# A change to a kernel

A Trainium2 kernel in Tile. Each change is traced through the code before it is run; then its result is given, and at the end why.

## The inputs

From the reference program:

~~~python
kernel_name = 'mk_gnn_resnorm_d2_gnn_r32_e9f945'
~~~

The reference program's inputs, by name, type and shape:

~~~text
x: float32 [3125, 128]
src: int32 [100000]
dst: int32 [100000]
edge_attr_16: float32 [100000, 16]
edge_weight: float32 [100000]
node_vec1: float32 [3125, 1]
L0_gnn_w_enc: float32 [128, 128]
L0_gnn_b_enc: float32 [128]
L0_gnn_g_enc: float32 [128]
L0_gnn_be_enc: float32 [128]
L0_gnn_w_time: float32 [32, 1]
L0_gnn_b_time: float32 [32]
L0_gnn_g_time: float32 [32]
L0_gnn_be_time: float32 [32]
L0_gnn_wm: float32 [2, 160, 320]
L0_gnn_bm: float32 [2, 160]
L0_gnn_gm: float32 [2, 160]
L0_gnn_bem: float32 [2, 160]
L0_gnn_wu: float32 [2, 160, 320]
L0_gnn_bu: float32 [2, 160]
L0_gnn_gu: float32 [2, 160]
L0_gnn_beu: float32 [2, 160]
L0_gnn_wg: float32 [2, 1, 160]
L0_gnn_bg: float32 [2, 1]
L0_gnn_w_out: float32 [128, 160]
L0_gnn_b_out: float32 [128]
L1_gnn_Wl: float32 [3, 128, 128]
L1_gnn_bl: float32 [3, 128]
L1_gnn_Wr: float32 [3, 128, 128]
L1_gnn_br: float32 [3, 128]
L1_gnn_We: float32 [3, 16, 128]
L1_gnn_att_w: float32 [3, 4, 32]
L1_gnn_bias: float32 [3, 128]
L1_gnn_gamma: float32 [3, 128]
L1_gnn_beta: float32 [3, 128]
L1_gnn_Wf: float32 [128, 128]
L1_gnn_bf: float32 [128]
~~~

## The kernel

This version passes the check below. Parts that the changes do not touch are left out, as marked.

~~~python
from contextlib import ExitStack, contextmanager
import numpy as np
import concourse.bass as bass
import concourse.tile as tile
from concourse import mybir
from concourse._compat import with_exitstack
F32 = mybir.dt.float32
BF = mybir.dt.bfloat16
I32 = mybir.dt.int32
AF = mybir.ActivationFunctionType
OP = mybir.AluOpType
AX = mybir.AxisListType
ET = mybir.EngineType
ds = bass.ds
N = 3125
K = 25
KD = K + 1
P = 125
ND = KD * P
E = 100000
EP = E + 128
J = 806
JM = 798
G = 6
NG, NGM = (J + G - 1) // G, JM // G
NHG, NHM = (J + 2) // 3, JM // 3
NB = 7
H = 128
D = 160
TD = 32
NH = 4
CH = 32
W1 = H + NH
SB = 3 * D
CG = 3
T = CG * G
AH0, AH1 = 8, 4
NEG = -1.0e30
PAD = 200.0
def chunk_times(chunks):
# ... lines 41 to 49 stand in the diff
    scat = {(g, i): at[g] + 6 + i * pace[g] / 6 for g in at for i in range(6)}
    add = {(g, i): scat[g, i] + pace[g] / 2 for g, i in scat}
    assert list(add.values()) == sorted(add.values())
    return b, at, scat, add
CHUNKS = [(g, g + CG - 1) for g in range(0, NGM - 4, CG)] + [(NGM - 4, NGM - 3), (NGM - 2,) * 2, (NGM - 1,) * 2]
TAIL = [(NGM, NG - 1)]
TAKES = [(1, 3, 9, 11), (1, 3, 9, 11, 17, 19), (1,)]
BANKS = (2, 2, 1)
def spaced(wanted, row, gap):
    starts = []
    for w in wanted:
        s = max(w, starts[-1] + gap if starts else 0)
        while any(sum(s + h - o in TAKES[row] for o in starts) >= BANKS[row] for h in TAKES[row]):
            s += 1
        starts.append(s)
    return starts
def points(summed, row):
    wanted, n = [], 0
    for d in range(K):
        tiles = min(JM, JM * ((d + 1) / K) ** 0.5 + 3)
        while summed(n) < tiles:
            n += 1
        wanted.append(n)
        if d in (10, 18):
            wanted.append(n + 4)
    starts = spaced(wanted, row, 1 if row == 2 else 5)
    return [(s, summed(s)) for s in starts]
ADDS = sorted(chunk_times(CHUNKS)[3].values())
POINTS = [points(lambda n: min(JM, 3 * (n - 3)), r) for r in range(2)]
POINTS.append(points(lambda n: sum(t < 6 * n for t in ADDS), 2))
def point_bounds():
    a = np.full((128, 3), -1.0, np.float32)
    for r, pts in enumerate(POINTS):
        assert len(pts) <= 128
        a[128 - len(pts):, r] = [j for _, j in pts]
    return a
V0 = [("b_enc", 128), ("g_enc", 128), ("be_enc", 128),
      ("w_time", 32), ("b_time", 32), ("g_time", 32), ("be_time", 32)]
for _l in range(2):
    V0 += [(f"{n}{_l}", D) for n in ("gm", "bem", "gu", "beu")]
NVB = sum(n for _, n in V0)
for _l in range(2):
    V0 += [(f"{n}{_l}", D) for n in ("bm", "bu")]
V0 += [("bg", 2), ("b_out", 128)]
V1 = []
for _i in range(3):
    V1 += [(f"{n}{_i}", 128) for n in ("bl", "br", "att")]
V1 += [("bf", 128)]
def offsets(v):
    o, d = 0, {}
    for n, s in v:
        d[n] = (o, s)
        o += s
    return d, o
O0, NV0 = offsets(V0)
O1, NV1 = offsets(V1)
def rows_bcast(ap, parts, offset, n):
    return bass.AP(tensor=ap.tensor, offset=ap.offset + offset, ap=[[0, parts], [1, n]])
@with_exitstack
def gnn_kernel(ctx: ExitStack, tc: tile.TileContext, x, src, dst, wgt, attr, nodev, bounds,
               vec0, vec1, cols1, w_enc, wm, wu, wg, w_out, wlr, we, wf, out):
    nc = tc.nc
    V, S, PE, PO = nc.vector, nc.scalar, nc.tensor, nc.gpsimd
    cp = ctx.enter_context(tc.tile_pool(name="consts", bufs=1))
    ctx.enter_context(tc.manual_schedule())
    cur = {}
    class Scratch:
        def tile(self, *a, **k):
            return cur["pool"].tile(*a, **k)
    @contextmanager
    def scratch(name):
        with tc.tile_pool(name=name, bufs=2, reuse_waits="tile") as p:
            old, cur["pool"] = cur.get("pool"), p
            yield p
            cur["pool"] = old
    sw = Scratch()
    def psum(name):
        return tc.tile_pool(name=name, bufs=1, space=bass.MemoryType.PSUM)
    def C(name, shape, dt=F32, pool=None):
        return (pool or cp).tile(shape, dt, name=name)
# ... lines 130 to 266 left out
    def at(a, q):
# ... lines 268 to 345 left out
    def branches(*pair):
# ... lines 347 to 349 left out
        def yes():
            with g as br:
                box.append(br)
# ... lines 353 to 482 left out
    with psum("pe0") as ps:
# ... lines 484 to 549 left out
        def t0(g):
# ... lines 551 to 590 left out
        pipe(NG3, [t0, t1, t2, t3, t4], {1: pre_points})
# ... lines 592 to 646 left out
    def tile_masks():
        c4 = sw.tile([128, 4, NB], F32, name="ends", bufs=1)
        for q, o in enumerate((128, 255, 127, 256)):
            nc.sync.dma_start(c4[:, q], bass.AP(tensor=keyrow.tensor, offset=keyrow.offset + o,
                                                ap=[[128, 128], [128 * 128, NB], [1, 1]]))
        t = sw.tile([128, 5, NB], F32, name="tmask", bufs=1)
        V.tensor_tensor(t[:, 0], c4[:, 0], c4[:, 2], op=OP.is_equal)
        V.tensor_copy(t[:, 1], t[:, 0])
        V.tensor_tensor(t[:, 3], c4[:, 1], c4[:, 3], op=OP.is_equal)
        V.tensor_tensor(t[:, 4], c4[:, 0], c4[:, 1], op=OP.is_equal)
# ... lines 657 to 661 left out
    def split_hops(key, d, full, view):
        def a(p, q):
            S.activation(at(view[:, :, 0], q(ET.Activation)), full(p), AF.Copy)
        def b(p, q):
            r = d["r", p] = sw.tile([P, D], F32, name="spl" + key)[:, :view.shape[-1]]
            V.tensor_tensor(r, full(p), at(view[:, :, 0], q(ET.DVE)), op=OP.subtract)
        def c(p, q):
            S.activation(at(view[:, :, 1], q(ET.Activation)), d["r", p], AF.Copy)
        def e(p, q):
            k = q(ET.DVE)
            V.tensor_tensor(at(view[:, :, 2], k), d.pop(("r", p)), at(view[:, :, 1], k), op=OP.subtract)
        return [a, b, c, e]
    def update_hops(l, ps):
# ... lines 675 to 679 left out
        def h0(p, q):
            k = q(ET.DVE)
            c = at(csw, k)
            if l == 0:
                t = sw.tile([P, 2], F32, name="pc0")
                ac = at(acc, k)
# ... lines 686 to 691 left out
            S.activation(hm[:, :D], at(hs, q(ET.Activation)), AF.Copy)
            m = sw.tile([P, D], F32, name="pm")
            V.scalar_tensor_tensor(m, v(f"bem{l}"), c[:, 1:2], at(acc, k)[:, :D], op0=OP.mult, op1=OP.add)
# ... lines 695 to 732 left out
        def h9(p, q):
            k = q(ET.DVE)
            hn = d["hn", p] = sw.tile([P, D], F32, name="phn", bufs=2)
            V.scalar_tensor_tensor(hn, d.pop(("z", p)), at(gate[:, l].unsqueeze(2), k), d.pop(("h", p))[:, :D],
# ... lines 737 to 742 left out
        def h11(p, q):
# ... lines 744 to 750 left out
            if l == 0:
                S.activation(at(hb, q(ET.Activation)), hn, AF.Copy)
        hops = [h0, h1, h2, h3, h4, h6, h7, h8, h9, h10, h11]
        if l == 0:
# ... lines 755 to 760 left out
            def h13(p, q):
# ... lines 762 to 767 left out
                S.activation(at(gate[:, 1].unsqueeze(2), q(ET.Activation)), t[:P, 2 * D:2 * D + 1], AF.Copy)
# ... lines 769 to 800 left out
        def g8(p, q):
# ... lines 802 to 804 left out
            S.activation(at(ha[:, :, :H], q(ET.Activation)), o, AF.Copy)
# ... lines 806 to 823 left out
    def edge_pass0(l):
# ... lines 825 to 889 left out
            scp[n] = ps.tile([P, 3, D + 2], F32, name="sc", bufs=2)
# ... lines 891 to 932 left out
        if l == 0:
# ... lines 934 to 951 left out
            for u in range(2 * NB):
                extra.setdefault(NHM - AH + u // 2, []).append(lambda u=u: pre_attr(u))
# ... lines 954 to 964 left out
        def steps(lo, hi, main):
# ... lines 966 to 1011 left out
        pts.rest(steps(0, NHM, True))
        left = nc.values_load(lt_i[l:l + 1, 0:1], min_val=0, max_val=1)
        with tc.If(left == 1):
            steps(NHM, NHG, False)
# ... lines 1016 to 1027 left out
    negs = C("negs", [1, 2 * NH * (T + 1)], pool=l1)
    V.memset(negs, NEG)
    vr1 = [C(f"vs{q}", [128, G, W1], pool=l1) for q in range(3)]
    def edge_pass1(li):
        AH = AH1
        with scratch(f"ew1{li}"), psum(f"pe1{li}") as ps:
# ... lines 1034 to 1051 left out
            def zmm(g, i):
                if i == 0:
                    zb[g] = []
                if i % 3 == 0:
                    zb[g].append(ps.tile([128, 3, W1], F32, name="z", bufs=3))
# ... lines 1057 to 1062 left out
            def score(g, b):
                c, s = part[g]
                n = len(tiles(g))
                if b == 0:
                    if s == 0:
                        AL[c] = sw.tile([128, NH * T], F32, name="AL", bufs=3)
# ... lines 1069 to 1077 left out
            def score_sum(g):
# ... lines 1079 to 1081 left out
                q = sw.tile([128, NH, G], F32, name="rs")
# ... lines 1083 to 1087 left out
            def nt(c):
                g0, g1 = span[c]
                return min(J, (g1 + 1) * G) - g0 * G
            def heads(a, c):
                return a[:, :NH * nt(c)].rearrange("p (h t) -> p h t", h=NH)
            def c_load(c):
# ... lines 1094 to 1096 left out
                for hd in range(NH):
                    nc.sync.dma_start(pn[hd * t:(hd + 1) * t], pens_d[:, j0:j0 + t].rearrange("q t e -> t q e"))
                cr = sw.tile([1, 4, T + 2], F32, name="crt", bufs=3)
                nc.sync.dma_start(cr[:, :, :t + 2], crow[:, j0:j0 + t + 2].unsqueeze(0))
                ch[c] = dict(pn=pn, cr=cr)
            def c_cut(c):
                t = nt(c)
                cr = ch[c]["cr"]
                pr = ch[c]["pr"] = sw.tile([1, 2, NH * (T + 1)], F32, name="pr", bufs=3)
                S.activation(pr.rearrange("p q t -> p (q t)"), negs, AF.Copy)
                S.activation(cut(pr, 0, t)[:, :, :t], cr[:, 3, :t].unsqueeze(1).to_broadcast([1, NH, t]), AF.Copy)
                S.activation(cut(pr, 1, t)[:, :, 1:], cr[:, 2, :t].unsqueeze(1).to_broadcast([1, NH, t]), AF.Copy)
            def cut(a, q, t):
                return a[:, q, :NH * (t + 1)].rearrange("p (h t) -> p h t", h=NH)
            def c0(c):
                R = NH * nt(c)
                d = ch[c]
                if c == len(CHUNKS) - 1:
                    d["mp"] = ps.tile([128, 512], F32, name="z", bufs=3)
                else:
                    d["mp"] = ps.tile([128, 512], F32, name="mc", bufs=1)
                PE.transpose(d["mp"][:R, 0:128], AL[c][:, :R], idf)
            def c1_(c):
                R = NH * nt(c)
                d = ch[c]
                d["L"] = sw.tile([128, 2, 128], F32, name="Lm")
                L = d["L"]
                V.tensor_tensor_scan(L[:R, 1], d["pn"][:R, 0], d["mp"][:R, 0:128], NEG, OP.add, OP.max)
                V.tensor_tensor_scan(L[:R, 0, ::-1], d["pn"][:R, 1, ::-1], L[:R, 1, ::-1], NEG, OP.add, OP.max)
            def c2(c):
                R = NH * nt(c)
                d = ch[c]
                for q, col in ((0, 0), (1, 127)):
                    PE.matmul(d["mp"][0:1, 128 + 128 * q:128 + 128 * q + R], d["L"][:R, 0, col:col + 1],
                              idf[:R, :R], start=True, stop=True)
            def c3(c):
                t = nt(c)
                R = NH * t
                d = ch[c]
                d["rw"] = rw = sw.tile([1, 2, NH * (T + 1)], F32, name="rw")
                d["sc"] = sw.tile([1, 2, NH * (T + 1)], F32, name="sc_")
                S.activation(cut(rw, 0, t)[:, :, t:], negs[:, :NH].unsqueeze(2), AF.Copy)
                S.activation(cut(rw, 0, t)[:, :, :t], d["mp"][0:1, 128:128 + R].rearrange("p (h t) -> p h t", h=NH),
                             AF.Copy)
                S.activation(cut(rw, 1, t)[:, :, 1:], d["mp"][0:1, 256:256 + R].rearrange("p (h t) -> p h t", h=NH),
                             AF.Copy)
                S.activation(cut(rw, 1, t)[:, :, 0:1],
                             negs[:, :NH].unsqueeze(2) if c == 0 else ch["carry"], AF.Copy)
            def c3s(c):
                t = nt(c)
                d = ch[c]
                cr, pr, rw, sc_ = d["cr"], d["pr"], d["rw"], d["sc"]
                cc = d["cc"] = sw.tile([1, 2, NH * T], F32, name="cc")
                W = NH * (t + 1)
                V.tensor_tensor_scan(sc_[:, 0, :W][:, ::-1], pr[:, 0, :W][:, ::-1], rw[:, 0, :W][:, ::-1], NEG,
                                     OP.add, OP.max)
                V.tensor_tensor_scan(sc_[:, 1, :W], pr[:, 1, :W], rw[:, 1, :W], NEG, OP.add, OP.max)
                V.tensor_tensor(heads(cc[:, 0], c), cut(sc_, 0, t)[:, :, 1:],
                                cr[:, 1, 1:t + 1].unsqueeze(1).to_broadcast([1, NH, t]), op=OP.add)
                V.tensor_tensor(heads(cc[:, 1], c), cut(sc_, 1, t)[:, :, :t],
                                cr[:, 1, :t].unsqueeze(1).to_broadcast([1, NH, t]), op=OP.add)
                ch["carry"] = cut(sc_, 1, t)[:, :, t:]
            def c4(c):
                R = NH * nt(c)
                d = ch[c]
                for q in range(2):
                    PE.matmul(d["mp"][:R, 384 + q:385 + q], d["cc"][:, q, :R], ones[0:1, 0:1], start=True, stop=True)
            def c5(c):
                R = NH * nt(c)
                d = ch[c]
                cs = sw.tile([128, 2], F32, name="ccs")
                S.activation(cs[:R], d["mp"][:R, 384:386], AF.Copy)
                L = d["L"]
                V.scalar_tensor_tensor(L[:R, 1], d["pn"][:R, 2], cs[:R, 1:2], L[:R, 0], op0=OP.add, op1=OP.max)
                V.scalar_tensor_tensor(L[:R, 0], d["pn"][:R, 3], cs[:R, 0:1], L[:R, 1], op0=OP.add, op1=OP.max)
            def c6(c):
                R = NH * nt(c)
                d = ch[c]
                PE.transpose(d["mp"][:, 0:R], d["L"][:R, 0], idf[:R, :R])
            def c7(c):
                t = nt(c)
                d = ch[c]
                DM[c] = sw.tile([128, NH * T], F32, name="DM", bufs=3)
                m = heads(d["mp"], c)
                V.tensor_tensor(heads(DM[c], c), heads(AL.pop(c), c), m, op=OP.subtract)
                f = d["f"] = sw.tile([1, NH], F32, name="ff1")
                V.tensor_tensor(f.unsqueeze(2), cut(d["rw"], 1, t)[:, :, 0:1], m[0:1, :, 0:1], op=OP.subtract)
                V.tensor_scalar(f, f, 0.0, None, op0=OP.min)
                S.activation(f, f, AF.Exp)
                V.tensor_scalar(f, f, -1.0, d["cr"][:, 0, 0:1], op0=OP.add, op1=OP.mult)
            def c9(c):
                g0 = span[c][0]
                PE.matmul(sct(g0)[:, 3 * W1:3 * W1 + NH], sb[g0][0:1, 0, :], ch[c]["f"], start=True, stop=True)
            def c10(c):
                g0 = span[c][0]
                ch.pop(c)
                k = kreg(ET.DVE, g0 * G)
                f = scp[g0][0][:, 3 * W1:3 * W1 + NH]
                a = ac1[:, ds(k, 1), :H].rearrange("p k (h c) -> p (k h) c", c=CH)
                V.scalar_tensor_tensor(a, f.unsqueeze(2).to_broadcast([P, NH, CH]), 1.0, a, op0=OP.add, op1=OP.mult)
                a = ac1[:, ds(k, 1), H:]
                V.scalar_tensor_tensor(a, f.unsqueeze(1), 1.0, a, op0=OP.add, op1=OP.mult)
            def prob(g):
                c, s = part[g]
                n = len(tiles(g))
                v = vr1[g % 3]
                S.activation(v[:, :n, H:].rearrange("p t h -> p h t"), heads(DM[c], c)[:, :, s * G:s * G + n], AF.Exp)
            def weigh(g):
                n = len(tiles(g))
                v = vr1[g % 3]
                (PO if g >= NGM - 6 and g % 2 else V).tensor_tensor(
                    v[:, :n, :H].rearrange("p t (h c) -> p t h c", c=CH),
                    gt.pop(g)[:, :n, :H].rearrange("p t (h c) -> p t h c", c=CH),
                    v[:, :n, H:].unsqueeze(3).to_broadcast([128, n, NH, CH]), op=OP.mult)
            def strans(g):
                n = len(tiles(g))
                sp = ps.tile([128, G, 128], BF, name="sp", bufs=1)
                o = oh.pop(g)
                for i in range(n):
                    PE.transpose(sp[:, i, :], o[:, i, :], idb)
                sb[g] = sw.tile([128, G, P], F32, name="S1", bufs=3)
                S.activation(sb[g][:, :n], sp[:, :n, :P], AF.Copy)
            def sct(g):
                t = ps.tile([P, 3 * W1 + NH], F32, name="sc", bufs=2)
                scp.setdefault(g, []).append(t)
                return t
            def scatter(g, i):
                if i == 3 or (i == 0 and g not in scp):
                    sct(g)
                PE.matmul(scp[g][-1][:, i % 3 * W1:(i % 3 + 1) * W1], sb[g][:, i, :], vr1[g % 3][:, i, :],
                          start=True, stop=True)
            def add(g, i):
                a = ac1[:, ds(kreg(ET.DVE, g * G + i), 1), :]
                V.tensor_tensor(a, scp[g][i // 3][:, i % 3 * W1:(i % 3 + 1) * W1].unsqueeze(1), a, op=OP.add)
            o_ = {}
            def p0(p, q):
                k = q(ET.DVE)
                rd = sw.tile([P, NH], F32, name="rd")
                ac = at(ac1, k)
                V.tensor_scalar(rd, ac[:, H:], 1e-16, None, op0=OP.add)
                V.reciprocal(rd, rd)
                o_[p] = sw.tile([P, NH, CH], F32, name="o1")
                V.tensor_tensor(o_[p], ac[:, :H].rearrange("p (h c) -> p h c", c=CH),
                                rd.unsqueeze(2).to_broadcast([P, NH, CH]), op=OP.mult)
            def p1(p, q):
                t = ps.tile([128, P], F32, name="ms", bufs=1)
                PE.transpose(t, o_[p].rearrange("p h c -> p (h c)"), idf[:P, :P])
                o_[p] = t
            def p2(p, q):
                S.activation(at(oT.rearrange("f (k p) -> f k p", p=P), q(ET.Activation)), o_.pop(p), AF.Identity,
                             bias=c1[:, 3 * li:3 * li + 1])
            def p3(p, q):
                k = q(ET.DVE)
                V.bn_stats(at(bst, k), at(oT.rearrange("f (k p) -> f k p", p=P), k))
            hops = [p0, p1, p2, p3]
            pts = Points(2, hops, [s for s, _ in POINTS[2]], tile_of(2))
            part = {g: (c, g - g0) for c, (g0, g1) in enumerate(CHUNKS + TAIL) for g in range(g0, g1 + 1)}
            span = CHUNKS + TAIL
            def stream(chunks, main):
                ev = []
                def emit(t, order, f, *a):
                    ev.append((t, order, len(ev), f, a))
                lo, hi = chunks[0][0], chunks[-1][1] + 1
                b, weights, scat, adds = chunk_times(chunks)
# ... lines 1261 to 1269 stand in the diff
                    if g >= lo + AH:
                        emit(6 * (g - AH), 0, gather, g)
                        emit(6 * (g - AH), 0, rows, g)
                    if g > lo:
                        emit(6 * (g - 1), 0, onehot, g)
                    emit(weights[g], 5, prob, g)
                    emit(weights[g], 5, strans, g)
                    emit(weights[g] + 3, 7, weigh, g)
                    for i in range(len(tiles(g))):
                        emit(6 * g + i, 3, zmm, g, i)
                        emit(scat[g, i], 4, scatter, g, i)
                        emit(adds[g, i], 8, add, g, i)
                    emit(6 * g + 3, 9, score, g, 0)
                    emit(6 * g + 6, 6, score, g, 1)
                    emit(6 * g + 6, 6, score_sum, g)
                last = int(max(adds.values())) // 6 + 1
                if main:
                    for s in range(last + 1):
                        emit(6 * s, 0.5, pts.step, s)
                for g in range(lo, min(lo + AH, hi)):
                    gather(g)
                    rows(g)
                onehot(lo)
                for _, _, _, f, a in sorted(ev, key=lambda e: e[:3]):
                    f(*a)
                return last + 1
            pts.rest(stream(CHUNKS, True))
            left = nc.values_load(lt_i[2:3, 0:1], min_val=0, max_val=1)
            with tc.If(left == 1):
                stream(TAIL, False)
                every = Points(2, hops, [2 * k for k in range(K)], lambda engine, p: p)
                every.rest(0)
            regs.clear()
    def node_update1(i):
        with scratch(f"nw1{i}"), psum(f"pn1{i}") as ps:
            if i < 2:
                PO.memset(acc, 0.0)
            mu = sw.tile([128, 6], F32, name="mu")
            V.bn_aggr(mu[:, 0:2], bst[:, :K])
            S.activation(mu[:, 2:3], mu[:, 1:2], AF.Sqrt, bias=eps)
            V.reciprocal(mu[:, 2:3], mu[:, 2:3])
            V.tensor_tensor(mu[:, 3:4], mu[:, 2:3], c1[:, 3 * i + 1:3 * i + 2], op=OP.mult)
            V.tensor_scalar(mu[:, 4:5], mu[:, 0:1], mu[:, 3:4], -1.0, op0=OP.mult, op1=OP.mult)
            V.tensor_tensor(mu[:, 5:6], mu[:, 4:5], c1[:, 3 * i + 2:3 * i + 3], op=OP.add)
            d = {}
            def cols(g):
                return oT[:, 3 * P * g:min(N, 3 * P * (g + 1))]
            def n0(g):
                S.activation(cols(g), cols(g), AF.Identity, scale=mu[:, 3:4], bias=mu[:, 5:6])
            def n1(g):
                V.scalar_tensor_tensor(cols(g), cols(g), 0.02, cols(g), op0=OP.mult, op1=OP.max)
            if i < 2:
                def mm(g, s):
                    p = ps.tile([128, 3, W1], F32, name="tb", bufs=4)
                    for q, k in enumerate(ks(g)):
                        PE.matmul(p[:P, q], oT[:, k * P:(k + 1) * P], wl[i + 1][:, s], start=True, stop=True)
                    d["p", g] = p
                def add(g, s, name):
                    m = len(ks(g))
                    f = d["f", g] = sw.tile([P, 3, W1], F32, name=name, bufs=5)
                    V.tensor_tensor(f[:, :m], d.pop(("p", g))[:P, :m],
                                    blr[i + 1][:P, s].unsqueeze(1).to_broadcast([P, m, W1]), op=OP.add)
                def n2(g):
                    mm(g, 0)
                def n3(g):
                    kk = ks(g)
                    add(g, 0, "fl")
                    (nc.sync if g % 2 else nc.scalar).dma_start(
                        tabL[i + 1].rearrange("(k p) f -> p k f", p=P)[:, kk[0]:kk[0] + len(kk)],
                        d.pop(("f", g))[:, :len(kk)])
                def t0(g):
                    mm(g, 1)
                def t1(g):
                    add(g, 1, "fr")
                def t2(g):
                    kk = ks(g)
                    S.activation(b31v[:, kk[0]:kk[0] + len(kk), 0], d["f", g][:, :len(kk)], AF.Copy)
                def t3(g):
                    kk = ks(g)
                    f = d["f", g][:, :len(kk)]
# ... lines 1350 to 1359 left out
                pipe(NG3, [t0, t1, t2, t3, t4, t5])
# ... lines 1361 to 1467 left out
def layout(i):
# ... lines 1469 to 1473 left out
    for n, s in V0:
        if n in ("bg", "b_out", "w_time") or "_" in n:
            vec0.append(g(n).reshape(-1))
        else:
            vec0.append(g(n[:-1])[int(n[-1])].reshape(-1))
# ... lines 1479 to 1501 left out
~~~

## The check

Each version is built for the chip and then run in the instruction-level simulator with its race detector on. The run must end, and the outputs must be finite and agree with the reference within bounds. A version can fail by a data race, a semaphore race, a deadlock, NaN or inf, wrong values, a read of memory that it has not written, or a refusal by the build. The simulator fills memory that was never written with NaN and refuses most reads of bytes that still belong to an earlier tile. Tile gives a tile its slot at its first write; tiles of one tag take their slots in the order in which the code first writes them, while other ready work may be reordered; a deadlock over slots is found when the kernel is built.

## Change 1, to the kernel above

~~~diff
--- before.py
+++ after.py
@@ -41,9 +41,12 @@
     end = 6 * (chunks[-1][1] + 1)
     b, at, pace = [], {}, {}
     for g0, g1 in chunks:
-        b.append(max(6 * (g1 + 1) + 3, b[-1] + 9 if b and g1 < chunks[-1][1] else 0))
+        late = g1 >= chunks[-1][1] - 4
+        steps = (0, 1, 2, 3, 3, 5, 6, 7, 8) if late else (0, 1, 4, 5, 6, 9, 10, 13, 14)
+        t0 = max(6 * (g1 + 1) + 3, b[-1][-1] + 1 if b and g1 < chunks[-1][1] else 0)
+        b.append([t0 + t for t in steps])
         for g in range(g0, g1 + 1):
-            at[g] = b[-1] + 9
+            at[g] = b[-1][-1] + 1
             if g - 1 in at:
                 at[g] = max(at[g], at[g - 1] + (3 if pace[g - 1] == 3 else 6 if at[g - 1] + 6 < end else 7))
             pace[g] = 6 if at[g] < end else 3
@@ -1261,9 +1264,9 @@
                 for q, cg in enumerate(chunks):
                     c = span.index(cg)
                     emit(6 * cg[0], 1, c_load, c)
-                    emit(b[q] - 6, 1, c_cut, c)
-                    for f, t in ((c0, 0), (c1_, 1), (c2, 2), (c3, 3), (c3s, 3), (c4, 5), (c5, 6), (c6, 7), (c7, 8)):
-                        emit(b[q] + t, 2, f, c)
+                    emit(b[q][0] - 6, 1, c_cut, c)
+                    for f, t in zip((c0, c1_, c2, c3, c3s, c4, c5, c6, c7), b[q]):
+                        emit(t, 2, f, c)
                     emit(scat[cg[0], 0], 2, c9, c)
                     emit(adds[cg[0], 0], 2, c10, c)
                 for g in range(lo, hi):
~~~

### Trace

1. Hunks.
 - Hunk 1 (`chunk_times`): `b` becomes a list of nine times per chunk. Early chunks spread c0..c7 over 14 steps, and late chunks (`g1 >= last - 4`) keep the old spacing, offsets 0 to 8. `at[g]` starts at the last of these plus 1, so `scat`, `add`, `ADDS` and `POINTS[2]` all move.
 - Hunk 2 (`stream`): c_cut uses `b[q][0] - 6`, and c0..c7 are zipped with `b[q]`. Tags reached include crt, pr, mc, z, Lm, rw, sc_, cc, ccs, ff1, AL, DM, S1, sc, plus `vr1`, `gt` and `oh`.

2. Forms. The zip has nine functions and nine times. The late tuple (0,1,2,3,3,5,6,7,8) equals the old offsets. `chunk_times` is used printed only as `[3]` for ADDS and in `stream`, so the new shape of `b` agrees with both uses.

3. Chunk list. NGM = 133 and NG = 135. CHUNKS has (0,2) to (126,128) as c = 0..42, then (129,130) = 43, (131,131) = 44, (132,132) = 45. `end` = 798. Late means g1 >= 128, which is c = 42 to 45. TAIL is one chunk, with g1 = 134, and is late.

4. First and middle trips. Chunk c has t0 = 21 + 18c, c7 at 35 + 18c, and `at[3c]` = 36 + 18c, then +6 and +12. c9 runs at 42 + 18c. Before, `at` was 30 + 18c, so everything after is 6 later. Does mc with `bufs=1` still fit? c0 of chunk c+1 is at 39 + 18c, after c7 at 35 + 18c, the last user. It fits.

5. Middle-trip tags.
 - AL, `bufs=3`: created at 18c + 3; AL of c-3 ends at 18c - 19.
 - crt: loaded at 18c, same end.
 - DM: written at 35 + 18c; the last prob of c-3 is at 36 + 18(c-3) + 12 = 18c - 6.
 - S1: strans at `at[g]`; the last scatter of g-3 is at `at[g]` - 18 + 11.
 All have their last reader emitted before the reuse.
 `gt` is now held from 6g - 24 to 6g + 39 instead of 6g + 33. Its tile line is left out, as is that of `oh`, so their buffer counts stay open.

6. The end, by hand. Chunk 41 (123,125): t0 = 759, last 773, at[123] = 774, at[124] = 780, at[125] = 786.
 Chunk 42: t0 = 777, c7 at 785, at[126] = max(786, 786 + 6) = 792, pace 6. at[127]: 792 + 6 = 798 is not below 798, so +7 gives 799, pace 3. at[128] = 802.
 Chunk 43: t0 = max(789, 786) = 789, c7 at 797, at[129] = max(798, 805) = 805, at[130] = 808.
 Chunk 44: t0 = max(795, 798) = 798, c7 at 806, at[131] = 811.
 Chunk 45: g1 equals the last, so t0 = 801, c7 at 809, at[132] = 814.

7. Does the sorted assertion on `add` hold? Group 126 adds 801..806. Group 127 adds 806.5..809. Group 128 starts at 809.5, and the rest follow at distance 3 with a span of 2.5. Sorted, so the assertion passes.

8. End-of-stream tags, late chunks.
 - mc: c0(44) at 798 after c7(43) at 797. c0(45) uses tag z.
 - DM: c7(45) at 809 takes the slot of DM 42, last read by prob(128) at 802.
 - Lm: c1_(45) at 802, and c6(43) at 796.
 - rw, sc_: c3(45) at 804; rw 43 ends at c7(43), 797, and the carry from sc_ 43 is read in c3(44) at 801.
 - S1: strans(129) at 805, with group 126's scatters ending at 803; strans(130) at 808, with 127's ending at 807.5. `vr1[g % 3]` has the same distances.
 These hold.

9. What about `ff1`? c7 makes `f = d["f"] = sw.tile([1, NH], F32, name="ff1")` without `bufs`, and the scratch pool has `bufs=2`. Its last reader is c9: `PE.matmul(sct(g0)..., sb[g0][0:1, 0, :], ch[c]["f"], ...)`, emitted at `scat[cg[0], 0]` = `at[g0]` + 6.
 Writes of f: 42 at 785, 43 at 797, 44 at 806, 45 at 809.
 Reads: 42 at 798, 43 at scat[129,0] = 811, 44 at 817, 45 at 820.
 f 44 takes the slot of f 42: 798 < 806, in order.
 f 45 takes the slot of f 43: the write is emitted at 809, but the reader of f 43 is emitted at 811. The reuse comes before the last use.

10. Was this already so before? Old values: at[125] = 780, at[126] = 786, at[127] = 792, at[128] = 799, at[129] = max(798, 802) = 802, so c9(43) was at 808 and c7(45) at 809. It fitted by one step. The extra 3 steps on at[129] reverse the order.

11. Can the PE run c9(43) ahead of the blocked Vector instruction? The kernel is under `tc.manual_schedule()`, and `stream` calls the functions in sorted time. The Vector write of f 45 must wait for c9(43). c9(43) first takes `sct(129)`, tag sc with `bufs=2`. Group 128 holds both slots with its two tiles, and the first is released only after add(128, 0..2), at 809.5 and later. Those are Vector instructions behind c7(45), and the Trainium skill gives the VectorE queue as strict FIFO. So Vector c7(45) waits for PE c9(43), which waits for Vector add(128, ·), behind c7(45). A closed cycle. The later position of the reader is itself a slot wait on an unemitted release.

12. Does the TAIL stream matter? It has one chunk of its own, so no third ff1 tile arises there, and the main stream is met first.

13. Weighing. The certain fault is the ff1 slot cycle between chunks 43 and 45, which depends on no timing. The unseen counts of `gt` and `oh` could only add an earlier slot wait of the same kind. No wrong value or race is reached first. Forecast: the build, or failing that the run, stops on a deadlock over slots.

Verdict before the run: it deadlocks (chance of passing: 4 in 100).

### Result

The version deadlocked.

~~~text
DeadlockException: Deadlock detected!
Tile ff1_65218 (needed by I-65219, InstTensorTensor from kernel.py::1186) is waiting for a slot of tag 'ff1' (without tag= or offset=, a tile's tag is its name) of pool 'ew10' (bufs=2); all of that tag's slots are held by ff1_65016, ff1_65170.
Tile sc_65225 (needed by I-65226, InstMatmult from kernel.py::1229) is waiting for a slot of tag 'sc' (without tag= or offset=, a tile's tag is its name) of pool 'pe10' (bufs=2); all of that tag's slots are held by sc_65179, sc_65200.
If the tiles on a line above must be live at the same time, raise bufs= for their tag or give some of them another tag.
  line 1501, in kernel: with tile.TileContext(nc) as tc:
~~~

## Trying a fix

Step 9 found it, and step 11 closes the cycle: ff1_65218 is chunk 45's `f`, ff1_65016 and ff1_65170 are those of chunks 43 and 44, and sc_65225 is the `sct(129)` tile of `c9`, behind group 128's two. Three `ff1` slots are needed.

~~~diff
--- before.py
+++ after.py
@@ -1183,5 +1183,5 @@
                 m = heads(d["mp"], c)
                 V.tensor_tensor(heads(DM[c], c), heads(AL.pop(c), c), m, op=OP.subtract)
-                f = d["f"] = sw.tile([1, NH], F32, name="ff1")
+                f = d["f"] = sw.tile([1, NH], F32, name="ff1", bufs=3)
                 V.tensor_tensor(f.unsqueeze(2), cut(d["rw"], 1, t)[:, :, 0:1], m[0:1, :, 0:1], op=OP.subtract)
                 V.tensor_scalar(f, f, 0.0, None, op0=OP.min)
~~~

With three slots, chunk 45's `f` at 809 takes chunk 42's slot, last read at 798. Vector then reaches `add(128, 2)` at 810.5, which frees `sc` before `c9(43)` at 811. The second tile of group 129 at 812.5 follows `add(128, 5)` at 812. The extra slot holds four floats, so space is a small risk. Left-out point bookkeeping and buffer counts remain, but the message lists no other waiting tag. Chance of passing: 88 in 100.

The patched version passed the check.

The run confirms three `ff1` slots, though the patched version was not run on a chip. The patch cures the fault for the check and gives up only a little SBUF; delaying `c7` of chunk 45 in `chunk_times` until after 811 is another place, which was not run. The cause's "`sct(129)` tile of `c9`, behind group 128's two" is false: line 1229 is `scatter`'s matmul, for 128's second tile; 127's second and 128's first hold the slots.

## Why change 1 failed

A tile gets its slot at its first write, in code order. The write of chunk 45's `f` therefore waits for `c9` of chunk 43, and the Vector instructions emitted behind that write wait with it.

The first of them that matters is `add(127, 5)`, also at 809 but with order 8, against order 2 for `c7`. By emission order it is the last reader of group 127's second `sc` tile. `scatter(128, 3)` at 809.5 wants that slot, since group 128's first tile has the other. PE stops there, ahead of `c9` of chunk 43 at 811, which is the last use of chunk 43's `ff1` slot and the first that could free one for chunk 45.

Before the change that `c9` was emitted one step ahead of the third write, and this protected the two slots. With `bufs=3` chunk 45 takes the slot of chunk 42, whose reader is emitted at 798.

On a chip. The build stops while the instructions are being ordered, so no program exists and nothing reaches a chip.

The trace in hindsight. The forecast was right. Steps 9 and 10 decided it and hold. Step 11 is false in one link, "Group 128 holds both slots with its two tiles", and so in placing the PE wait at `sct(129)`; the missing release is `add(127, 5)` at 809, not `add(128, 0..2)`. Step 5 left the `gt` and `oh` counts open because their lines are left out. The patched version passed with those lines unchanged, so they hold.

To carry over. When a change moves the emission times of a software-pipelined stream, list for each tag the first write of every later tile against the last reader of the tile whose slot it takes, over the last uneven chunks too. For a reader that comes late, follow each engine's queue to the first slot wait it meets.
